# Finer row loads for the second image and finer-grained save semaphores in the attention phase

A Trainium2 kernel in raw Bass, reviewed for correctness before it was run.

## The reference

~~~python
import numpy as np
import jax
import jax.numpy as jnp
def _softmax(x, axis=-1):
    return jax.nn.softmax(x, axis=axis)
def _gelu(x):
    return jax.nn.gelu(x, approximate=True)
def _silu(x):
    return jax.nn.silu(x)
def _sigmoid(x):
    return jax.nn.sigmoid(x)
def _layernorm(x, axis=-1, eps=1e-05):
    m = jnp.mean(x, axis=axis, keepdims=True)
    v = jnp.var(x, axis=axis, keepdims=True)
    return (x - m) / jnp.sqrt(v + eps)
def _scatter_add(tgt, idx, src, axis=0):
    return tgt.at[idx].add(src)
def _segment_sum(src, seg, n):
    return jax.ops.segment_sum(src, seg, n)
kernel_name = 'mk_conv_preact_d2_conv_nhwc192_r2_d35baf'
def setup_inputs(seed: int=0):
    np.random.seed(seed)
    _w = jnp.asarray
    def _rec_inputs():
        import jax
        import jax.numpy as jnp
        _gk = jax.random.key(seed)
        x = -0.0002221 + 1 * jax.random.normal(jax.random.fold_in(_gk, 1), (2, 128, 128, 96), jnp.float32)
        return x
    x = _rec_inputs()
    def _L0_conv_setup():
        import jax, jax.numpy as jnp
        import numpy as np
        DN = ('NHWC', 'HWIO', 'NHWC')
        def _mdta(x, w_qkv, b_qkv, w_dw, b_dw, temperature, w_out, b_out):
            B, H, W, C = x.shape
            heads = temperature.shape[1]
            c = C // heads
            qkv = jax.lax.conv_general_dilated(x, w_qkv, (1, 1), 'SAME', dimension_numbers=DN) + b_qkv
            qkv = jax.lax.conv_general_dilated(qkv, w_dw, (1, 1), 'SAME', dimension_numbers=DN, feature_group_count=3 * C) + b_dw
            q, k, v = jnp.split(qkv, 3, axis=-1)
            def to_heads(t):
                return t.reshape(B, H * W, heads, c).transpose(0, 2, 3, 1)
            q, k, v = (to_heads(q), to_heads(k), to_heads(v))
            q = q / jnp.maximum(jnp.linalg.norm(q, axis=-1, keepdims=True), 1e-12)
            k = k / jnp.maximum(jnp.linalg.norm(k, axis=-1, keepdims=True), 1e-12)
            attn = jnp.einsum('bhcn,bhdn->bhcd', q, k) * temperature
            attn = jax.nn.softmax(attn, axis=-1)
            out = jnp.einsum('bhcd,bhdn->bhcn', attn, v)
            out = out.transpose(0, 3, 1, 2).reshape(B, H, W, C)
            out = jax.lax.conv_general_dilated(out, w_out, (1, 1), 'SAME', dimension_numbers=DN) + b_out
            return out
        key = jax.random.key(seed)
        ks = jax.random.split(key, 5)
        B, H, W, C = (2, 128, 128, 96)
        heads = 4
        x = jax.random.normal(ks[0], (B, H, W, C), dtype=jnp.float32)
        w_qkv = jax.random.normal(ks[1], (1, 1, C, 3 * C), dtype=jnp.float32) * 0.05
        b_qkv = jnp.zeros((3 * C,), dtype=jnp.float32)
        w_dw = jax.random.normal(ks[2], (3, 3, 1, 3 * C), dtype=jnp.float32) * 0.05
        b_dw = jnp.zeros((3 * C,), dtype=jnp.float32)
        temperature = jnp.ones((1, heads, 1, 1), dtype=jnp.float32)
        w_out = jax.random.normal(ks[3], (1, 1, C, C), dtype=jnp.float32) * 0.05
        b_out = jnp.zeros((C,), dtype=jnp.float32)
        return {'x': x, 'w_qkv': w_qkv, 'b_qkv': b_qkv, 'w_dw': w_dw, 'b_dw': b_dw, 'temperature': temperature, 'w_out': w_out, 'b_out': b_out}
    _L0_conv_all = _L0_conv_setup()
    _L0_conv_in = {k: v for k, v in _L0_conv_all.items() if k in ('w_qkv', 'b_qkv', 'w_dw', 'b_dw', 'temperature', 'w_out', 'b_out')}
    del _L0_conv_all
    def _L1_conv_setup():
        import jax, jax.numpy as jnp
        import numpy as np
        G = 16
        K = 3
        key = jax.random.key(seed)
        feature = jax.random.normal(key, (2, 64, 96, 96), dtype=jnp.float32)
        return {'feature': feature}
    _L1_conv_all = _L1_conv_setup()
    _L1_conv_in = {k: v for k, v in _L1_conv_all.items() if k in ()}
    del _L1_conv_all
    return {'x': x, 'L0_conv_w_qkv': _L0_conv_in['w_qkv'], 'L0_conv_b_qkv': _L0_conv_in['b_qkv'], 'L0_conv_w_dw': _L0_conv_in['w_dw'], 'L0_conv_b_dw': _L0_conv_in['b_dw'], 'L0_conv_temperature': _L0_conv_in['temperature'], 'L0_conv_w_out': _L0_conv_in['w_out'], 'L0_conv_b_out': _L0_conv_in['b_out']}
def reference(x, L0_conv_w_qkv, L0_conv_b_qkv, L0_conv_w_dw, L0_conv_b_dw, L0_conv_temperature, L0_conv_w_out, L0_conv_b_out):
    import jax
    import jax.numpy as jnp
    def _L0_conv_ref(x, w_qkv, b_qkv, w_dw, b_dw, temperature, w_out, b_out):
        import jax, jax.numpy as jnp
        import numpy as np
        DN = ('NHWC', 'HWIO', 'NHWC')
        def _mdta(x, w_qkv, b_qkv, w_dw, b_dw, temperature, w_out, b_out):
            B, H, W, C = x.shape
            heads = temperature.shape[1]
            c = C // heads
            qkv = jax.lax.conv_general_dilated(x, w_qkv, (1, 1), 'SAME', dimension_numbers=DN) + b_qkv
            qkv = jax.lax.conv_general_dilated(qkv, w_dw, (1, 1), 'SAME', dimension_numbers=DN, feature_group_count=3 * C) + b_dw
            q, k, v = jnp.split(qkv, 3, axis=-1)
            def to_heads(t):
                return t.reshape(B, H * W, heads, c).transpose(0, 2, 3, 1)
            q, k, v = (to_heads(q), to_heads(k), to_heads(v))
            q = q / jnp.maximum(jnp.linalg.norm(q, axis=-1, keepdims=True), 1e-12)
            k = k / jnp.maximum(jnp.linalg.norm(k, axis=-1, keepdims=True), 1e-12)
            attn = jnp.einsum('bhcn,bhdn->bhcd', q, k) * temperature
            attn = jax.nn.softmax(attn, axis=-1)
            out = jnp.einsum('bhcd,bhdn->bhcn', attn, v)
            out = out.transpose(0, 3, 1, 2).reshape(B, H, W, C)
            out = jax.lax.conv_general_dilated(out, w_out, (1, 1), 'SAME', dimension_numbers=DN) + b_out
            return out
        return _mdta(x, w_qkv, b_qkv, w_dw, b_dw, temperature, w_out, b_out)
    def _L1_conv_ref(feature):
        import jax, jax.numpy as jnp
        import numpy as np
        G = 16
        K = 3
        B, C, H, W = feature.shape
        Cg = C // G
        Hm, Wm = (H - K + 1, W - K + 1)
        L = Hm * Wm
        slices = [feature[:, :, ki:ki + Hm, kj:kj + Wm] for ki in range(K) for kj in range(K)]
        patches = jnp.stack(slices, axis=2)
        motif = patches.reshape(B, G, Cg * 9, L).reshape(B, G, 9, Cg, L)
        gram = jnp.einsum('bgjcl,bgjdl->bgjcd', motif, motif)
        sq = jnp.einsum('bgjcl,bgjcl->bgjc', motif, motif)
        d2 = sq[..., :, None] + sq[..., None, :] - 2.0 * gram
        eye = jnp.eye(Cg, dtype=bool)
        d2 = jnp.where(eye, jnp.inf, d2)
        nn_idx = jnp.argmin(d2, axis=-1)
        u_max = jnp.max(nn_idx, axis=-1)
        c_max = jnp.sum(nn_idx == u_max[..., None], axis=-1).astype(feature.dtype)
        motif_nn = jnp.take_along_axis(motif, u_max[..., None, None], axis=3)
        term = jnp.floor(motif * motif_nn * c_max[..., None, None] / Cg)
        batch_mask = (jnp.arange(B) != 0).astype(feature.dtype).reshape(B, 1, 1, 1, 1)
        out_ser = motif * batch_mask + term
        ser2 = out_ser.reshape(B, G, 9 * Cg, L).reshape(B, G, Cg, 9, Hm, Wm)
        out = jnp.zeros((B, G, Cg, H, W), feature.dtype)
        for k in range(K * K):
            ki, kj = (k // K, k % K)
            out = out.at[:, :, :, ki:ki + Hm, kj:kj + Wm].add(ser2[:, :, :, k])
        return out.reshape(B, C, H, W)
    def _gn(v, G=32, eps=1e-05):
        B_, H_, W_, C_ = v.shape
        g = v.reshape(B_, H_, W_, G, C_ // G)
        m = jnp.mean(g, axis=(1, 2, 4), keepdims=True)
        s = jnp.var(g, axis=(1, 2, 4), keepdims=True)
        return ((g - m) / jnp.sqrt(s + eps)).reshape(v.shape)
    def _ln_c(v, eps=1e-06):
        m = jnp.mean(v, axis=-1, keepdims=True)
        s = jnp.var(v, axis=-1, keepdims=True)
        return (v - m) / jnp.sqrt(s + eps)
    def _ln_t(v, eps=1e-05):
        m = jnp.mean(v, axis=-1, keepdims=True)
        s = jnp.var(v, axis=-1, keepdims=True)
        return (v - m) / jnp.sqrt(s + eps)
    def _to_tokens(v):
        B_, H_, W_, C_ = v.shape
        return v.reshape(B_, H_ * W_, C_)
    def _from_tokens(t, like):
        return t.reshape(like.shape)
    x = x + _L0_conv_ref(_gn(x), L0_conv_w_qkv, L0_conv_b_qkv, L0_conv_w_dw, L0_conv_b_dw, L0_conv_temperature, L0_conv_w_out, L0_conv_b_out)
    x = x + _L1_conv_ref(_gn(x))
    return x
_drawn_inputs = setup_inputs
def setup_inputs(seed=0):
    import zlib
    import numpy as np
    out = dict(_drawn_inputs(seed))
    spreads = {'L0_conv_b_qkv': (0.0, 0.289),
     'L0_conv_b_dw': (0.0, 0.1),
     'L0_conv_temperature': (1.0, 0.6),
     'L0_conv_b_out': (0.0, 0.1)}
    factors = {}
    for name, (base, spread) in spreads.items():
        noise = np.random.default_rng([zlib.crc32(name.encode()), seed]).standard_normal(out[name].shape)
        drawn = base * np.exp(spread * noise) if base else spread * noise
        out[name] = jnp.asarray(drawn.astype(out[name].dtype))
    for name, factor in factors.items():
        out[name] = (out[name] * factor).astype(out[name].dtype)
    return out
~~~

## The kernel before

This version passed the check below.

Parts that the change does not touch are left out, as marked.

~~~python
from contextlib import ExitStack
import concourse.bass as bass
from concourse import mybir
ALU = mybir.AluOpType
ACT = mybir.ActivationFunctionType
X = mybir.AxisListType.X
F32 = mybir.dt.float32
F16 = mybir.dt.float16
BF16 = mybir.dt.bfloat16
I32 = mybir.dt.int32
U32 = mybir.dt.uint32
P = 128
B, H, W, C = 2, 128, 128, 96
HEADS = 4
HC = C // HEADS
CV = C + 1
GN = 32
GC = C // GN
TAPS = [(dy, dx) for dy in range(3) for dx in range(3)]
WSCALE = 1024.0
PLANE = W * C
MG = 16
MC = 8
KK = 9
MR = MC * KK
HM, WM = W - 2, C - 2
ROUND = 1.5 * 2.0 ** 23
BIG = 1.0e30
TWO_ONES = 0x3C003C00
PADW = W + 2
XCR = C + 6
QROWS = 32
NQ = H // QROWS
CK = 3 * MC
CW = 5 * CK
HH = C // 2
SLOTS = 12
SLOT = 8 * PADW
WV = C + 64
V_TERMS = ((0, 2, ALU.subtract), (1, 2, ALU.add), (2, 1, ALU.subtract), (3, 1, ALU.subtract))
SLAB = 16
SLABS = H // SLAB
AHEAD_ROWS = 33
# ... lines 44 to 89 left out
def group_stats_root(nc, act, k, ps, mom, summed, rooted):
    act.wait_ge(summed, 2)
    nc.scalar.activation(mom[:, 1, :], ps[:, 1, :], ACT.Sqrt, bias=k["eps"][:, 0:1]).then_inc(rooted, 1)
def channel_moments(nc, dve, c, k, part, mom, mom_c, ps, ps_col, sems):
    group_stats(nc, dve, c, k["stats"], k["dev"], part, ps, mom, sems["stat_ready"], sems["stat_summed"],
                sems["stat_rooted"])
    c.then_wait(nc.vector.tensor_copy(mom_c[0:1].rearrange("p m (g j) -> p m g j", j=GC),
                                      mom[0:1].unsqueeze(3).to_broadcast([1, 2, GN, GC])))
    dve.sem_inc(sems["mom_row"], 1)
    dve.wait_ge(sems["mom_col"], 1)
    nc.vector.tensor_scalar(k["mom_t"][:, 0:1], ps_col[0:C, 0:1], -1.0, None, ALU.mult)
    c.then_wait(nc.vector.tensor_copy(k["mom_t"][:, 1:2], ps_col[0:C, 1:2]))
    dve.sem_inc(sems["mom_col"], 1)
def channel_moments_sums(nc, pe, k, part, mom_c, ps, ps_col, sems):
    group_stats_sums(nc, pe, k, part, ps, sems["stat_ready"], sems["stat_summed"])
    pe.wait_ge(sems["mom_row"], 1)
    for j in range(2):
        last = nc.tensor.matmul(ps_col[0:C, j:j + 1], mom_c[0:1, j, :], k["ident"][0:1, 0:1], start=True, stop=True)
    last.then_inc(sems["mom_col"], 1)
STACKS, STACKS_C = 4, 9
def stack_weights(eng, hi, lo, wa, wb, sem):
# ... lines 111 to 119 left out
def prepare(nc, k, ins, x, img, att_sems):
    BLOCK = 4 * C
    with ExitStack() as ctx:
        sb = lambda n, s, d: ctx.enter_context(nc.sbuf_tensor(n, s, d))
        psum = lambda n: ctx.enter_context(nc.psum_tensor(n, [P, 512], F32))
        sem = lambda n: ctx.enter_context(nc.semaphore(n))
# ... lines 126 to 153 left out
        IDENT, COMBINED, DIAG = 2, 6, 7
# ... lines 155 to 276 left out
                nc.scalar.activation(taps[:, :, 3 * i:3 * i + 3], dw_t[:, 0:2, u:KK:3], ACT.Copy, scale=WSCALE)
                nc.scalar.activation(k["taps_v"][:, 3 * i:3 * i + 3], dw_t[:, 2, u:KK:3], ACT.Copy, scale=WSCALE)
            nc.scalar.activation(w_t[:].rearrange("p h c -> p (h c)"), ps_t[0:C, 0:2 * CV], ACT.Copy).then_inc(made, 1)
            act.wait_ge(made, 2)
            act.wait_ge(zeroed, COMBINED)
            for t in range(12):
                last = nc.scalar.activation(diag_w[:, 0, t, :], k["ident"][0:C, 0:C], ACT.Identity,
                                            scale=taps[:, 0, t:t + 1])
                if t % 4 == 3:
                    last.then_inc(diag_a, 1)
            for j in range(6):
                h, g = divmod(j, 3)
                at = (slice(None), slice(4 * g, 4 * g + 4), slice(C * h, C * h + C))
                act.wait_ge(folded, j + 1)
                product = ps_w[j][0:CV, 0:BLOCK].rearrange("p (t o) -> p t o", o=C)
                nc.scalar.activation(wqk_hi[at], product, ACT.Copy)
                nc.scalar.activation(w_32[at], product, ACT.Copy).then_inc(rounded, 1)
            act.wait_ge(split, 6)
            stack_rest(act, wqk_hi, wqk_lo, k["wc"], stacked_c)
            group_stats_root(nc, act, k, sums, mom, att_sems["stat_summed"], att_sems["stat_rooted"])
        @block.tensor
        def _(pe):
            pe.wait_ge(zeroed, IDENT)
            pe.wait_ge(made, 1)
            rows = lambda n: k["ident"][0:n, 0:n]
            for h in range(3):
                of = w_aug[:, 2 * C:3 * C] if h == 2 else w_qk[:, C * h:C * h + C]
                nc.tensor.transpose(ps_t[0:C, CV * h:CV * h + CV], of, rows(CV))
            for h in range(3):
                of = dw[:, 2 * C:3 * C] if h == 2 else dw_qk[:, C * h:C * h + C]
                last = nc.tensor.transpose(dw_t[:, h, :], of, rows(KK + 1))
            last.then_inc(turned, 1)
            pe.wait_ge(made, 2)
            for j in range(6):
                h, g = divmod(j, 3)
                if h == 0:
                    pe.wait_ge(diag_a, g + 1)
                else:
                    pe.wait_ge(zeroed, DIAG)
                last = nc.tensor.matmul(ps_w[j][0:CV, 0:BLOCK], w_t[:, h, :],
                                        diag_w[:, h, 4 * g:4 * g + 4, :].rearrange("p t o -> p (t o)"), start=True,
                                        stop=(g != 1), skip_group_check=True)
                if g == 1:
                    for i in range(2):
                        last = nc.tensor.matmul(ps_w[j][0:CV, 3 * C * i:3 * C * i + C], last_c[:, :],
                                                b_mid[:, i, C * h:C * h + C], start=False, stop=True,
                                                skip_group_check=True)
                last.then_inc(folded, 1)
            channel_moments_sums(nc, pe, k, part, mom_c, sums, ps_col, att_sems)
ATT_SEMS = ("stat_ready", "stat_summed", "stat_rooted", "a_dve", "padded", "ones_in", "turned", "normed", "v0_made",
            "v_made", "hi_done", "lo_done", "mom_row", "mom_col", "conv_done", "s_made", "t_made", "d_made", "y_made",
            "qk_hi", "qk_lo", "gram_done", "gram_out", "att", "att_pe", "att_act", "wf_split", "pivot_in", "pivot_out",
            "outs", "o_s", "o_t", "o_a", "evac") \
    + ("rows_ready0", "rows_ready1", "parts_in0", "parts_in1", "parts_in2", "saved0", "saved1", "saved2",
       "dup_in0", "dup_in1", "dup_in2")
def attention(nc, b, k, x, img, shared, v_dram, x1_rows, x1_out, sems):
    UNITS = H // 4
    PAIRS = H // 2
    MOVES = 5
    AHEAD = 3
    RELOADS = 3
    AGAIN = list(range(16, UNITS - SLOTS)) + list(range(16))
    ORDER = list(range(24, UNITS)) + list(range(UNITS - SLOTS, 24)) + AGAIN
    CHUNKS = (3, 2, 0, 1)
    STRETCHES = ((0, 8), (8, 14), (14, 22), (22, UNITS))
    slot_out = [ORDER[n % SLOTS] % SLOTS for n in range(UNITS)]
    C2 = 2 * C
    with ExitStack() as ctx:
        sb = lambda n, s, d: ctx.enter_context(nc.sbuf_tensor(f"{n}{b}", s, d))
        psum = lambda n, s: ctx.enter_context(nc.psum_tensor(f"{n}{b}", s, F32))
        xa = shared[:, 0:SLOTS * SLOT].rearrange("p (s i x) -> p s i x", s=SLOTS, i=8)
        xb = sb("xb", [P, SLOTS, 8, PADW], F16)
        xc = sb("xc", [XCR, SLOTS, 8, PADW], F16)
        z = sb("z", [C, 18, W], F32)
        vt = sb("vt", [C, 2, 8, W], F32)
        low = sb("low", [C, 3, 8, PADW], F16)
        part = sb("part", [P, GN], F32)
        mom_t = k["mom_t"]
        side = sb("side", [P, 2, 2, C2], F32)
        td = sb("td", [P, 2, 2, C2], F32)
        y = sb("y_s", [P, 2, 2, C2], F32)
        qk = sb("qk", [P, 4, 2, 2 * C2], F16)
        gram = sb("gram", [C, 2, C2], F32)
        g_sum = sb("g_sum", [C, 2, C], F32)
        diag = sb("diag", [C, 2, C], F32)
        inv = sb("inv", [C, 3, 2], F32)
        sc = sb("sc", [HH, 2, HH], F32)
        small = sb("small", [HH, 5, 2], F32)
        probs = sb("probs", [HH, 2, C], F32)
        mix = sb("mix", [C, C], F32)
        dev_w = (y[:].rearrange("p s r o -> p (s r o)")[:, 0:20 * GN]
                 .rearrange("p (a g e) -> p a g e", a=2, g=GN))
        wfa, wfb = sb("wfa", [P, 12, C], F16), sb("wfb", [P, 12, C], F16)
        wfc = sb("wfc", [XCR, 4, C], F16)
        ps = [psum(f"ps_a{j}_", [P, 2, 512]) for j in range(2)]
        ps_g = psum("ps_g", [P, 512])
        ps_f = psum("ps_s", [P, 512])
        ps_s = ps_f[:, 0:2 * GN].rearrange("p (a g) -> p a g", g=GN)
        ps_w = psum("ps_w", [P, 2, 512])
        (stat_ready, stat_summed, stat_rooted, dve_own, padded, ones_in, turned, normed, v0_made, v_made, hi_done,
         lo_done, mom_row, mom_col, conv_done, s_made, t_made, d_made, y_made, qk_hi, qk_lo, gram_done, gram_out, att,
         att_pe, att_act, wf_split, pivot_in, pivot_out, outs, o_s, o_t, o_a, evac) = (sems[n] for n in ATT_SEMS[:34])
        rows_ready = [sems[f"rows_ready{j}"] for j in range(2)]
        parts_in = [sems[f"parts_in{j}"] for j in range(3)]
        dup_in = [sems[f"dup_in{j}"] for j in range(3)]
        saved = [sems[f"saved{j}"] for j in range(3)]
        spreads = [len(range(j, UNITS, 3)) for j in range(3)]
        in_slot = lambda t, s: t[:, s].rearrange("p i x -> p (i x)")
        flat = lambda t, u: in_slot(t, u % SLOTS)
        dram = lambda t, u: t[:, SLOT * u:SLOT * u + SLOT]
        def reloads_seen(m):
            r = (UNITS + m) % 3
            return 16 * MOVES * spreads[r] + 16 * RELOADS * (len(range(r, UNITS + m, 3)) - spreads[r])
        LINES = (1, 2, 0, 3)
        wide = (ps[1][:, 0, :], ps[1][:, 1, :], ps_w[:, 0, :], ps_w[:, 1, :])
        rest = (ps[0][:, 0, :], ps[0][:, 1, :], ps_g[:, :], ps_f[:, :])
        taps_of = lambda bank: bank[:, 0:3 * C].rearrange("p (t o) -> p t o", o=C)
        tail_of = lambda bank: bank[:, 3 * C:4 * C]
        PARTS = ((3, 32, 0, 32), (2, 32, 2, 32), (0, 32, 4, 32), (1, 16, 6, 16), (1, 16, 8, 16))
        rows_of = lambda u: slice(0 if u == 0 else 4 * u + 1, min(4 * u + 5, H))
        block = ctx.enter_context(nc.Block())
        @block.sync
        def _(sp):
            def load_stretch(j):
                if b == 0:
                    return
                if j >= 2:
                    sp.wait_ge(turned, STRETCHES[j - 2][1] + 1)
                rows = slice(rows_of(STRETCHES[j][0]).start, rows_of(STRETCHES[j][1] - 1).stop)
                sp.dma_start(img[:, rows, :], x[b][:, rows, :]).then_inc(rows_ready[j % 2], 16)
            def spread(u):
                sp.wait_ge(lo_done, u + 1)
                lo = lambda c, d: low[32 * c:32 * c + 32, u % 3].rearrange("p i x -> p (i x)")[:, d:SLOT]
                done = parts_in[u % 3]
                sp.dma_start(flat(xa, u)[C:P], lo(0, 0)).then_inc(done, 16)
                sp.dma_start(flat(xb, u)[C:P], lo(1, 0)).then_inc(done, 16)
                for dx in range(3):
                    sp.dma_start(flat(xc, u)[32 * dx:32 * dx + 32, 0:SLOT - dx], lo(2, dx)).then_inc(done, 16)
            def save(u):
                sp.wait_ge(parts_in[u % 3], 16 * MOVES * (u // 3 + 1))
                sp.wait_ge(dup_in[u % 3], 16 * (u // 3 + 1))
                for t, d, n in ((xa, v_dram[0], P), (xb, v_dram[1], P), (xc, v_dram[2], C)):
                    sp.dma_start(dram(d, u), flat(t, u)[0:n]).then_inc(saved[u // 8], 16)
            def reload(m):
                u, slot, done = AGAIN[m], slot_out[m], parts_in[(UNITS + m) % 3]
                sp.wait_ge(outs, 2 * m + 2)
                sp.wait_ge(done, reloads_seen(m))
                for t, d, n in ((xa, v_dram[0], P), (xb, v_dram[1], P), (xc, v_dram[2], C)):
                    sp.dma_start(in_slot(t, slot)[0:n], dram(d, u)).then_inc(done, 16)
            sp.dma_start(xc[C:XCR].rearrange("p s i x -> p s (i x)"),
                         k["ones_v"][:, :].unsqueeze(1).to_broadcast([6, SLOTS, SLOT])).then_inc(ones_in, 16)
            sp.wait_ge(padded, 2)
            for u in range(AHEAD):
                spread(u)
            load_stretch(1)
            for u in range(UNITS):
                if u == 2:
                    load_stretch(2)
                if u == 8:
                    load_stretch(3)
                if u + AHEAD < UNITS:
                    spread(u + AHEAD)
                if u < UNITS - SLOTS:
                    save(u)
            def store(j):
                q = CHUNKS[j]
                sp.wait_ge(evac, (j + 1) * (QROWS // 4))
                rows = slice(QROWS * q, QROWS * q + QROWS)
                sp.dma_start(x1_rows[:, QROWS * C * q:QROWS * C * (q + 1)],
                             img[:, rows, :].rearrange("p a c -> p (a c)")).then_inc(x1_out, 16)
            for m in range(len(AGAIN)):
                reload(m)
                if m % 8 == 7 and b == 0:
                    store(m // 8)
            if b == 0:
                for j in range(len(AGAIN) // 8, NQ):
                    store(j)
        @block.gpsimd
        def _(pool):
            nc.gpsimd.memset(z[:, 0, :], 0.0).then_inc(padded, 1)
            nc.gpsimd.memset(xc[0:C, :, 7, W:PADW], 0.0)
            for col in (0, W + 1):
                nc.gpsimd.memset(xa[0:C, :, :, col:col + 1], 0.0)
                last = nc.gpsimd.memset(low[:, :, :, col:col + 1], 0.0)
            last.then_inc(padded, 1)
            def v_terms(u, which):
                at, out = 4 * (u % 4), vt[:, u % 2].rearrange("p (j i) x -> p i j x", i=4)
                row = lambda d: z[:, at + d:at + d + 3:2, :]
                if 0 in which:
                    if u == UNITS - 1:
                        nc.gpsimd.memset(z[:, at + 5, :], 0.0).then_inc(padded, 1)
                        pool.wait_ge(padded, 3)
                    pool.wait_ge(normed, u + 2)
                    if u >= 2:
                        pool.wait_ge(lo_done, u - 1)
                for i, (p_, q_, op) in enumerate(V_TERMS):
                    if i in which:
                        last = nc.gpsimd.tensor_tensor(out[:, i], row(p_), row(q_), op)
                if 3 in which:
                    last.then_inc(v_made, 1)
            def even_sum(n):
                pool.wait_ge(s_made, n + 1)
                if n >= 2:
                    pool.wait_ge(y_made, n - 1)
                nc.gpsimd.tensor_tensor(td[:, n % 2, 0], side[:, n % 2, 0], side[:, n % 2, 1], ALU.add
                                        ).then_inc(t_made, 1)
            pool.wait_ge(padded, 2)
            for u in range(1, AHEAD + 1):
                v_terms(u, range(4))
            nc.gpsimd.memset(probs[:], 0.0)
            for n in range(PAIRS):
                even_sum(n)
                if n // 2 + 1 + AHEAD < UNITS:
# ... lines 490 to 498 left out
        def _(dve):
# ... lines 500 to 642 left out
            def part_stats(j, groups):
                q, rows = PARTS[j][:2]
                row = QROWS * q + (QROWS - rows if j == len(PARTS) - 1 else 0)
                for g in groups:
                    last = nc.vector.bn_stats(k["stats"][:, g, j, :], img[:, row:row + rows, GC * g:GC * g + GC])
# ... lines 648 to 658 left out
                c.then_wait(nc.vector.scalar_tensor_tensor(dev_w[:, 1, :, of], dev_w[:, 1, :, of],
                                                           float(rows * GC // 2), each(2), ALU.mult, ALU.add))
            def first_sums():
                c.then_wait(nc.vector.tensor_reduce(k["sums"][:, 0], dev_w[:, :, :, 0:6], X, ALU.add))
            def pivot_sum():
                c.then_wait(nc.vector.tensor_tensor(part[:, :], stat(0)[:, :, 0, 1], stat(0)[:, :, 1, 1], ALU.add))
                dve.sem_inc(pivot_in, 1)
            def pivot_copy():
                dve.wait_ge(pivot_out, 1)
                c.then_wait(nc.vector.tensor_scalar(k["pivot"][:, :], ps_s[:, 0, :], 0.5, None, ALU.mult))
            def share(n, first, steps, j):
                i = n - first
                if 0 <= i < steps:
                    groups = range(GN * i // steps, GN * (i + 1) // steps)
                    if i == 0:
                        dve.wait_ge(evac, min(first, 8 * (j + 1)))
                    last = part_stats(j, groups)
                    if i == steps - 1:
                        c.then_wait(last)
            for n in range(UNITS):
                outer_rows(n)
                if n > 0:
                    inner_rows(n - 1)
                share(n, 8, 8, 0)
                share(n, 16, 6, 1)
                share(n, 24, 5, 2)
                share(n, 28, 4, 3)
                if n == 16:
                    pivot_sum()
                if n == 18:
                    pivot_copy()
                if n == 20:
                    part_sums(0)
                if n == 22:
                    part_sums(1)
                if n == 29:
                    part_sums(2)
                if n == 30:
                    first_sums()
            inner_rows(UNITS - 1)
            dve.wait_ge(evac, UNITS)
            c.then_wait(part_stats(4, range(GN)))
            part_sums(3, 2)
            c.then_wait(nc.vector.tensor_reduce(k["sums"][:, 1], dev_w[:, :, :, 6:10], X, ALU.add))
        @block.scalar
        def _(act):
            def high(u):
                if u == 0:
                    act.wait_ge(v0_made, 1)
                else:
                    act.wait_ge(v_made, u)
                if u >= SLOTS:
                    act.wait_ge(conv_done, 4 * (u - SLOTS) + 4)
                    act.wait_ge(saved[(u - SLOTS) // 8], 16 * 3 * min(8, UNITS - SLOTS - (u - SLOTS) // 8 * 8))
                nc.scalar.activation(xa[0:C, u % SLOTS, :, 1:W + 1], vt[:, u % 2], ACT.Identity, scale=mom_t[:, 1:2]
                                     ).then_inc(hi_done, 1)
            def duplicate(u):
                act.wait_ge(hi_done, u + 1)
                act.dma_start(flat(xb, u)[0:C], flat(xa, u)[0:C]).then_inc(dup_in[u % 3], 16)
            def centred(rows, src):
                return nc.scalar.activation(z[:, rows, :].rearrange("p r x -> p (r x)"), src, ACT.Identity,
                                            bias=mom_t[:, 0:1])
            def norm(u):
                act.wait_ge(turned, u + 2)
                if u >= 4:
                    act.wait_ge(v_made, u - 3)
                s, at = u % 2, 4 * (u % 4) + 2
                n = 3 if u == UNITS - 1 else 4
                if u % 4 == 3 and n == 4:
                    centred(slice(0, 2), ps_w[0:C, s, 2 * W:4 * W])
                centred(slice(at, at + n), ps_w[0:C, s, 0:n * W]).then_inc(normed, 1)
            def inner(n):
                act.wait_ge(conv_done, 2 * n + 1)
                if n >= 2:
                    act.wait_ge(t_made, n - 1)
                    act.wait_ge(d_made, n - 1)
                nc.scalar.activation(side[:, n % 2], ps[n % 2][:, 1, 0:2 * C2].rearrange("p (r o) -> p r o", r=2),
                                     ACT.Copy).then_inc(s_made, 1)
            def qk_high(n):
                act.wait_ge(y_made, n + 1)
                if n >= 4:
                    act.wait_ge(gram_done, n - 3)
                nc.scalar.activation(qk[:, n % 4, :, 0:C2], y[:, n % 2], ACT.Copy).then_inc(qk_hi, 1)
            def lay_out(t):
                i, d = divmod(t, 3)
                by = k["taps_v"][:, t:t + 1]
                for to, of in ((k["wv_u"][:, t, 0:C], slice(0, C)), (k["wv_u"][:, t, C:WV], slice(0, WV - C)),
                               (k["wv_c"][:, i, 32 * d:32 * d + 32], slice(64, C))):
                    nc.scalar.activation(to, k["w_v"][:, of], ACT.Identity, scale=by)
            act.wait_ge(turned, 1)
            centred(slice(1, 2), ps_w[0:C, 1, 0:W]).then_inc(normed, 1)
            for u in range(3):
                norm(u)
            act.wait_ge(padded, 2)
            for u in range(AHEAD):
                high(u)
                duplicate(u)
                if u + 3 < AHEAD + 2:
                    norm(u + 3)
            for u in range(UNITS):
                inner(2 * u)
                if u + AHEAD < UNITS:
                    high(u + AHEAD)
                qk_high(2 * u)
                if u + AHEAD < UNITS:
                    duplicate(u + AHEAD)
                inner(2 * u + 1)
                if u + AHEAD + 2 < UNITS:
                    norm(u + AHEAD + 2)
                qk_high(2 * u + 1)
                if b == 0 and 4 <= u < 16:
                    lay_out(u - 4)
            act.wait_ge(gram_done, PAIRS + 1)
# ... lines 772 to 795 left out
        def _(pe):
            def rows_in(u):
                if b > 0:
                    j = sum(u >= end for _, end in STRETCHES)
                    pe.wait_ge(rows_ready[j % 2], 16 * (j // 2 + 1))
            def turn(u):
# ... lines 802 to 810 left out
            def conv(out, u, slot, j, lines, wa, wb, wc, ready=None):
                for i in lines:
                    mm = lambda a, w, first, end: nc.tensor.matmul(out(i), a, w, start=first, stop=end)
                    edge = (u == 0 and j == 0 and i == 0) or (u == UNITS - 1 and j == 1 and i == 3)
                    if ready is not None:
                        ready(i)
# ... lines 817 to 823 left out
            PLACE = ((0, 0), (1, 0), (1, 1), (0, 1))
            INNER, OUTER = (1, 2), (0, 3)
# ... lines 826 to 854 left out
            LAG = 2
            for u in range(UNITS):
                pe.wait_ge(parts_in[u % 3], 16 * MOVES * (u // 3 + 1))
                pe.wait_ge(dup_in[u % 3], 16 * (u // 3 + 1))
                for n in (2 * u, 2 * u + 1):
                    conv_qk(n)
                    if n % 2 == 0 and u + 3 + AHEAD < UNITS:
                        turn(u + 3 + AHEAD)
                    if n >= LAG:
# ... lines 864 to 922 left out
GRAM_SEMS = ("m_ready", "m_summed", "m_rooted", "m_dve", "m_set_up", "m_normed", "m_hi", "m_lo", "turned_h", "turned_l",
             "out_h", "out_l", "chunk_done", "f_out", "grams_out", "post_pe", "post_act", "picks", "picks_spread",
             "pick_pe", "grams_out2", "next_in", "next_stats", "lo_first", "sum_done", "sum_out0", "sum_out1")
def motif_grams(nc, b, k, img, shared, fc_ahead, x_after, f_dram, x1_rows, x1_out, att_sems, sems):
    CHUNK = 24
    COLS = CHUNK + 2
    PIECE = 12
    PIECES = C // PIECE
    HALF = PIECE // 2
    UNITS = C // 2
    PER_PIECE = PIECE // 2
    PER_CHUNK = CHUNK // 2
    SHARES = 9
    BLOCKS = 31
    XP = W + 2
    TCOLS = MG * COLS * CK
    LAG = 2
    with ExitStack() as ctx:
        sb = lambda n, s, d: ctx.enter_context(nc.sbuf_tensor(f"{n}{b}", s, d))
# ... lines 942 to 968 left out
        bank = [ctx.enter_context(nc.psum_tensor(f"ps_m{j}_{b}", [P, 512], F32)) for j in range(8)]
        acc, ps_hi, ps_lo = bank[0:4], bank[4:6], bank[6:8]
        ps_s, ps_t, ps_a = bank[7], bank[4:7], bank[0:2]
        (ready, summed, rooted, own, set_up, normed, hi_done, lo_done, turn_hi, turn_lo, out_hi, out_lo, chunk_done,
         f_out, gram_out, post_pe, post_act, picks, picks_spread, pick_pe, gram_out2, next_in,
         next_stats, lo_first, sum_done, *sum_out) = (sems[n] for n in GRAM_SEMS)
        SUM_ROWS, SUM_PART = 8, 16
        NORM_EVERY = 6 if b == 0 else 3
        SUM_FIRST = UNITS - 2 * (H // SUM_ROWS) + 1
        PER = 6
# ... lines 979 to 985 left out
        def places(u):
            q = min(u // PER_CHUNK, C // CHUNK - 1)
            at = [(q, 2 * u - CHUNK * q)]
            return ([(q - 1, CHUNK)] if u == PER_CHUNK * q and q > 0 else []) + at
        block = ctx.enter_context(nc.Block())
        @block.sync
# ... lines 992 to 1032 left out
        def _(act):
# ... lines 1034 to 1054 left out
            for u in range(UNITS):
                out(u)
                if u % PER_PIECE == PER_PIECE - 1 and u // PER_PIECE + 2 < PIECES:
                    high(u // PER_PIECE + 2)
            for j in (0, 2):
# ... lines 1060 to 1063 left out
            for j in range(3):
                n = min(PER, MG - PER * j)
                act.wait_ge(post_pe, j + 1)
                nc.scalar.activation(g_turn[:, PER * j:PER * j + n, :],
# ... lines 1068 to 1070 left out
        def _(pe):
# ... lines 1072 to 1082 left out
            def turn(u):
                if u == 0:
                    pe.wait_ge(set_up, 4 if b == 0 else 13)
                if u < PER_PIECE and u % (PER_PIECE // 2) == 0:
                    pe.wait_ge(hi_done, u // (PER_PIECE // 2) + 1)
                    pe.wait_ge(lo_first, u // (PER_PIECE // 2) + 1)
                if u >= PER_PIECE and u % PER_PIECE == 0:
                    pe.wait_ge(hi_done, u // PER_PIECE + 2)
                    pe.wait_ge(lo_done, u // PER_PIECE)
# ... lines 1092 to 1100 left out
            def first_need(m):
                q = min(m // 8, 3)
                return min(3 * m + 5, CHUNK * q + COLS - 1, C - 1) // 2
            def gram(m, groups=range(MG)):
                q = min(m // 8, 3)
                s, at = q % 2, 3 * m - CHUNK * q
                last = None
# ... lines 1108 to 1132 left out
            for u in range(UNITS):
                turn(u)
                while m < BLOCKS and first_need(m) <= u - LAG:
                    gram(m)
                    m += 1
# ... lines 1138 to 1171 left out
        def _(dve):
# ... lines 1173 to 1211 left out
            def next_share(u):
                q, at = divmod(u, PER_CHUNK)
                if x_after is not None and at < SHARES:
                    if u % PER_CHUNK == 0:
                        dve.wait_ge(next_in, 16 * (q + 1))
# ... lines 1217 to 1227 left out
            def sum_rows(t):
                q, at = t * SUM_ROWS // SUM_PART, t * SUM_ROWS % SUM_PART
                if t == 0:
                    dve.wait_ge(normed, PIECES + 1)
                if q >= 2 and at == 0:
                    dve.wait_ge(sum_out[q % 2], 16 * (q // 2))
                rows = [(0, SUM_ROWS, 2)]
# ... lines 1235 to 1255 left out
            for u in range(UNITS):
                if u % NORM_EVERY == 0 and u // NORM_EVERY + 2 < PIECES:
                    norm(u // NORM_EVERY + 2)
                out(u)
                next_share(u)
                if b > 0 and u >= SUM_FIRST and (u - SUM_FIRST) % 2 == 0:
                    sum_rows((u - SUM_FIRST) // 2)
            for j in (1, 3):
# ... lines 1264 to 1266 left out
            for j in range(3):
                n = min(PER, MG - PER * j)
                third = slice(PER * j, PER * j + n)
                dve.wait_ge(post_pe, 3 + j + 1)
# ... lines 1271 to 1281 left out
            c.then_wait(nc.vector.scalar_tensor_tensor(
                d2[:], blk[:], -2.0, ps_a[0][0:MR, 0:MG * MC].rearrange("p (g d) -> p g d", d=MC), ALU.mult, ALU.add))
            c.then_wait(nc.vector.tensor_reduce(mn[:, :], d2[:], X, ALU.min))
            c.then_wait(nc.vector.tensor_tensor(d2[:], d2[:], mn[:, :].unsqueeze(2).to_broadcast([MR, MG, MC]),
                                                ALU.is_equal))
            c.then_wait(nc.vector.tensor_tensor(tmp[:], iota8, d2[:], ALU.mult))
            c.then_wait(nc.vector.tensor_reduce(mn[:, :], tmp[:], X, ALU.min))
            dve.sem_inc(pick_pe, 1)
            dve.wait_ge(post_pe, 8)
# ... lines 1291 to 1316 left out
def motif_terms(nc, b, k, x, room, shared, fc_ahead, f_dram, out, gram_sems, att_sems):
    R = SLAB
    N = SLABS
    SLOTS = 4
    OUTS = 2
    NR = R + 2
    BR = 4
    HALF = NR // 2
    PRODS, RNDS = 4, 3
    with ExitStack() as ctx:
        sb = lambda n, s, d: ctx.enter_context(nc.sbuf_tensor(f"{n}{b}", s, d))
        sem = lambda n: ctx.enter_context(nc.semaphore(f"{n}{b}"))
# ... lines 1329 to 1347 left out
        acc = [ctx.enter_context(nc.psum_tensor(f"acc{s}_{b}", [P, R // BR, 512], F32)) for s in range(2)]
# ... lines 1349 to 1359 left out
        LAST = (N - 2, N - 1)
        after = {i: number[(i, KK - 1)] + 1 for i in range(N)}
        landings = lambda i: 16 * sum(1 if j < 2 else 2 for j in range(i % SLOTS, i + 1, SLOTS))
        last_row = lambda i: min(R * i + R - 1, HM - 1)
        def product_made(eng, n):
            eng.wait_ge(prod_p if on_pool[n] else prod_v, sum(p == on_pool[n] for p in on_pool[:n + 1]))
# ... lines 1366 to 1394 left out
        def _(sp):
# ... lines 1396 to 1400 left out
            for n, (i, sh) in enumerate(steps):
                if sh >= 1:
# ... lines 1403 to 1405 left out
                    sp.dma_start(near[MC - sh:P:MC, i % SLOTS, run(i)], near2[MC - sh:P:MC, i % SLOTS, run(i)]
                                 ).then_inc(moved[i % 2], 16)
                if sh == 5 and i + 2 < N:
                    if i >= 2:
                        product_made(sp, number[(i - 2, KK - 1)])
                        product_made(sp, number[(i - 2, KK - 2)])
                    load_rows(fc, f_dram, i + 2, fc_in)
                if sh == 4 and i == N - 2 and room is not None:
                    product_made(sp, number[(N - 3, KK - 1)])
                    rows = slice(0, AHEAD_ROWS)
                    sp.dma_start(room[:, rows, :], x[b + 1][:, rows, :]).then_inc(att_sems["rows_ready0"], 16)
                if sh == 7 and i in LAST:
                    sp.wait_ge(stored[i % OUTS], 16 * (i // OUTS))
                    sp.dma_start(done_rows[:, i % OUTS, :], out_p[:, R * i * C:(R * i + R) * C]).then_inc(last_rows, 16)
            for i in LAST:
                for h in range(2):
                    sp.wait_ge(out_ready, LAST[0] + 2 * (i - LAST[0]) + h + 1)
                    rows = slice((R * i + R // 2 * h) * C, (R * i + R // 2 * h + R // 2) * C)
                    sp.dma_start(out_p[:, rows], done_rows[:, i % OUTS, R // 2 * C * h:R // 2 * C * (h + 1)]
                                 ).then_inc(last_rows, 16)
            sp.wait_ge(last_rows, 16 * 3 * len(LAST))
            for j in range(OUTS):
                sp.wait_ge(stored[j], 16 * (N // OUTS - sum(i % OUTS == j for i in LAST)))
        @block.gpsimd
        def _(pool):
# ... lines 1431 to 1446 left out
            for n, (i, sh) in enumerate(steps):
                if sh in (1, 3, 5, 7) and i + 2 < N:
                    product_made(pool, n)
                    if sh == 1 and i + 2 == N - 1:
                        nc.gpsimd.memset(near[:, (i + 2) % SLOTS, R * C:NR * C], 0.0).then_inc(edged, 1)
                    h = sh // 2 % 2
                    gather(i + 2, sh // 4, part_run(i + 2, h), h)
                if i >= 2 and sh == 2:
                    add_out(i - 2)
                if on_pool[n]:
# ... lines 1457 to 1459 left out
        def _(dve):
# ... lines 1461 to 1483 left out
            LAG = 2
            for n in range(len(steps) + LAG):
                if n < len(steps) and not on_pool[n]:
                    product_inputs(dve, n)
                    product(nc.vector, n).then_inc(prod_v, 1)
                if n >= LAG:
                    overshoot(n - LAG)
            dve.wait_ge(last_rows, 16 * len(LAST))
            for i in LAST:
                dve.wait_ge(acc_done, after[i])
# ... lines 1494 to 1499 left out
        def _(act):
# ... lines 1501 to 1509 left out
            for n, (i, sh) in enumerate(steps):
# ... lines 1511 to 1518 left out
                nc.scalar.activation(rnd[:, n % RNDS], rnd_m[:, n % 2], ACT.Identity,
                                     bias=k["minus_round"][:, 0:1]).then_inc(rnd_done, 1)
                if i >= 2 and sh == 0:
                    finish(i - 2)
        @block.tensor
        def _(pe):
            for n, (i, sh) in enumerate(steps):
                dx = TAPS[sh][1]
                bank = acc[i % 2]
                if sh == 0:
                    if i == 0 and b + 1 < B:
                        channel_moments_sums(nc, pe, k, part, mom_c, next_sums, next_col, att_sems)
                    if i == 1 and b + 1 < B:
                        pe.wait_ge(att_sems["mom_col"], 2)
                    if i >= 2:
# ... lines 1534 to 1547 left out
def build(nc, x, w_qkv, b_qkv, w_dw, b_dw, temperature, w_out, b_out, out):
    f_dram = [nc.dram_tensor(f"f_planes{b}", (H, PLANE), F32).ap() for b in range(B)]
    v_dram = [[nc.dram_tensor(f"v_{n}{b}", (r, (H // 4 - SLOTS) * SLOT), F16).ap() for n, r in (("a", P), ("b", P), ("c", C))]
# ... lines 1551 to 1553 left out
    with ExitStack() as ctx:
        sb = lambda n, s, d: ctx.enter_context(nc.sbuf_tensor(n, s, d))
# ... lines 1556 to 1576 left out
        x1_out = ctx.enter_context(nc.semaphore("x1_out"))
        gram_sems = {n: ctx.enter_context(nc.semaphore(n)) for n in GRAM_SEMS}
        att_sems = {n: ctx.enter_context(nc.semaphore(n)) for n in ATT_SEMS}
        fc_ahead = ctx.enter_context(nc.semaphore("fc_ahead"))
        shared = sb("shared", [P, SLOTS * SLOT], F16)
        held = ExitStack()
        img = held.enter_context(nc.sbuf_tensor("img0", [P, H, C], F32))
        prepare(nc, k, ins, x, img, att_sems)
        for b in range(B):
# ... lines 1586 to 1589 left out
            img = held.enter_context(nc.sbuf_tensor(f"img{b + 1}", [P, H, C], F32)) if b + 1 < B else None
            motif_terms(nc, b, k, x, img, shared, fc_ahead, f_dram[b], out, gram_sems, att_sems)
_INS = ["x", "L0_conv_w_qkv", "L0_conv_b_qkv", "L0_conv_w_dw", "L0_conv_b_dw", "L0_conv_temperature",
        "L0_conv_w_out", "L0_conv_b_out"]
def kernel(**inputs):
# ... lines 1595 to 1600 left out
    for name in _INS:
        a = np.ascontiguousarray(inputs[name])
        arrays[f"in_{name}"] = a
        args.append(nc.dram_tensor(f"in_{name}", a.shape, my.dt.from_np(a.dtype), kind="ExternalInput").ap())
    out = nc.dram_tensor("out_0", (B, H, W, C), F32, kind="ExternalOutput").ap()
# ... lines 1606 to 1609 left out
~~~

## The change

The attention phase loads the second image's rows in stretches while earlier rows are being transposed, and it saves early value slots to DRAM before they are reused. The change replaces three long stretches after the first with two-unit stretches, each issued from the sync queue as an earlier one has been consumed, so the transposes wait for less data at a time. It also splits the save completion into five semaphores of four units each, so the scalar engine can overwrite a slot once a group of four has been saved rather than eight.

~~~diff
--- before.py
+++ after.py
@@ -326,9 +326,9 @@
 ATT_SEMS = ("stat_ready", "stat_summed", "stat_rooted", "a_dve", "padded", "ones_in", "turned", "normed", "v0_made",
             "v_made", "hi_done", "lo_done", "mom_row", "mom_col", "conv_done", "s_made", "t_made", "d_made", "y_made",
             "qk_hi", "qk_lo", "gram_done", "gram_out", "att", "att_pe", "att_act", "wf_split", "pivot_in", "pivot_out",
             "outs", "o_s", "o_t", "o_a", "evac") \
-    + ("rows_ready0", "rows_ready1", "parts_in0", "parts_in1", "parts_in2", "saved0", "saved1", "saved2",
+    + ("rows_ready0", "rows_ready1", "parts_in0", "parts_in1", "parts_in2", "saved0", "saved1", "saved2", "saved3", "saved4",
        "dup_in0", "dup_in1", "dup_in2")
 def attention(nc, b, k, x, img, shared, v_dram, x1_rows, x1_out, sems):
     UNITS = H // 4
     PAIRS = H // 2
@@ -337,9 +337,9 @@
     RELOADS = 3
     AGAIN = list(range(16, UNITS - SLOTS)) + list(range(16))
     ORDER = list(range(24, UNITS)) + list(range(UNITS - SLOTS, 24)) + AGAIN
     CHUNKS = (3, 2, 0, 1)
-    STRETCHES = ((0, 8), (8, 14), (14, 22), (22, UNITS))
+    STRETCHES = ((0, 8),) + tuple((u, u + 2) for u in range(8, UNITS, 2))
     slot_out = [ORDER[n % SLOTS] % SLOTS for n in range(UNITS)]
     C2 = 2 * C
     with ExitStack() as ctx:
         sb = lambda n, s, d: ctx.enter_context(nc.sbuf_tensor(f"{n}{b}", s, d))
@@ -378,9 +378,10 @@
          att_pe, att_act, wf_split, pivot_in, pivot_out, outs, o_s, o_t, o_a, evac) = (sems[n] for n in ATT_SEMS[:34])
         rows_ready = [sems[f"rows_ready{j}"] for j in range(2)]
         parts_in = [sems[f"parts_in{j}"] for j in range(3)]
         dup_in = [sems[f"dup_in{j}"] for j in range(3)]
-        saved = [sems[f"saved{j}"] for j in range(3)]
+        SAVES = 4
+        saved = [sems[f"saved{j}"] for j in range((UNITS - SLOTS) // SAVES)]
         spreads = [len(range(j, UNITS, 3)) for j in range(3)]
         in_slot = lambda t, s: t[:, s].rearrange("p i x -> p (i x)")
         flat = lambda t, u: in_slot(t, u % SLOTS)
         dram = lambda t, u: t[:, SLOT * u:SLOT * u + SLOT]
@@ -415,9 +416,9 @@
             def save(u):
                 sp.wait_ge(parts_in[u % 3], 16 * MOVES * (u // 3 + 1))
                 sp.wait_ge(dup_in[u % 3], 16 * (u // 3 + 1))
                 for t, d, n in ((xa, v_dram[0], P), (xb, v_dram[1], P), (xc, v_dram[2], C)):
-                    sp.dma_start(dram(d, u), flat(t, u)[0:n]).then_inc(saved[u // 8], 16)
+                    sp.dma_start(dram(d, u), flat(t, u)[0:n]).then_inc(saved[u // SAVES], 16)
             def reload(m):
                 u, slot, done = AGAIN[m], slot_out[m], parts_in[(UNITS + m) % 3]
                 sp.wait_ge(outs, 2 * m + 2)
                 sp.wait_ge(done, reloads_seen(m))
@@ -428,13 +429,12 @@
             sp.wait_ge(padded, 2)
             for u in range(AHEAD):
                 spread(u)
             load_stretch(1)
+            load_stretch(2)
             for u in range(UNITS):
-                if u == 2:
-                    load_stretch(2)
-                if u == 8:
-                    load_stretch(3)
+                if u % 2 == 0 and u // 2 + 3 < len(STRETCHES):
+                    load_stretch(u // 2 + 3)
                 if u + AHEAD < UNITS:
                     spread(u + AHEAD)
                 if u < UNITS - SLOTS:
                     save(u)
@@ -708,9 +708,9 @@
                 else:
                     act.wait_ge(v_made, u)
                 if u >= SLOTS:
                     act.wait_ge(conv_done, 4 * (u - SLOTS) + 4)
-                    act.wait_ge(saved[(u - SLOTS) // 8], 16 * 3 * min(8, UNITS - SLOTS - (u - SLOTS) // 8 * 8))
+                    act.wait_ge(saved[(u - SLOTS) // SAVES], 16 * 3 * SAVES)
                 nc.scalar.activation(xa[0:C, u % SLOTS, :, 1:W + 1], vt[:, u % 2], ACT.Identity, scale=mom_t[:, 1:2]
                                      ).then_inc(hi_done, 1)
             def duplicate(u):
                 act.wait_ge(hi_done, u + 1)
~~~

## The check

The check is the build for the chip, then a run in the instruction-level simulator with its race detector on. The run must end, and the outputs must be finite and agree with the reference within bounds. The ways it can end:

A. it passes
B. a data race: two accesses to the same memory (SBUF, PSUM or DRAM) that nothing orders, a PSUM bank conflict among them
C. a semaphore race: a wait that different increments can meet, or an increment or clear that is not ordered with a wait and can change what the wait sees
D. deadlock or hang: instructions wait on each other for ever, whether the build finds the cycle, the simulator stops, or the run times out
E. NaN or inf turns up in an output or on the way
F. wrong values: finite, but they differ from the reference by more than the check allows
G. a read of memory that was never written or still holds another tile's data, or an access out of bounds
H. the build refuses the kernel: no space, an operand or instruction that the hardware rules do not allow, or a check of the builder such as low-precision accumulation
I. the chip stops the program with an error

## The review, before the run

**Save semaphores.** `UNITS` is 32 and `SLOTS` is 12, so units 0 to 19 are saved. `SAVES = 4` gives five semaphores, matching the added `saved3` and `saved4`.
- Each group receives 4 units × 3 DMAs × 16 = 192, and `high(u)` waits for exactly `16 * 3 * SAVES` = 192. Only the complete group can reach that value, so DMA completion order does not matter.
- Unit u reuses the slot of u−12, which is always in group `(u - SLOTS) // SAVES`. Units 12 to 31 together wait on all five groups.
- The later `reload` therefore still follows every save through `hi_done`, the convolutions and `outs`.
- `high(12)` runs in scalar trip 9 and needs saves 0 to 3 from sync trips 0 to 3, so no cycle arises there.
- `ATT_SEMS[:34]` still names the same 34 semaphores, because the new names come after them. The reset between images is not shown. For the two added names it would matter only for late units of image 1.

**Row ranges and counts.** `STRETCHES` now has 13 entries: (0,8), (8,10), …, (30,32).
- Stretch 0 is rows 0 to 32, which matches `AHEAD_ROWS = 33`. Stretch 1 is rows 33 to 40, and the last one ends at row 128. There is no gap or overlap.
- `rows_in` maps units 8 and 9 to stretch 1, 10 and 11 to stretch 2, and so on. It waits for `16 * (j // 2 + 1)` on alternating semaphores.
- Each load of stretch j waits until stretch j−2 is transposed, so two loads never mix on one semaphore.

**Order on the sync queue, image 1.** This is the place that deserves the least trust. For b = 0, `load_stretch` returns at once, so only b = 1 is exposed.

`norm(u)` waits for `turned` at u + 2, so `turn(u)` brings the count to u + 2. The tensor loop issues `turn(u + 3 + AHEAD)`, which is `turn(u + 6)`, in trip u. Units 0 to 5 must therefore be turned before the loop. Each trip starts with `pe.wait_ge(parts_in[u % 3], 16 * MOVES * (u // 3 + 1))`.

- **Before the loop.** The sync queue issues `spread(0)` to `spread(2)`, then `load_stretch(1)`, which has no wait. `load_stretch(2)` waits for `turned` ≥ 9, which is `turn(7)` in tensor trip 1. That trip needs only `spread(0)` and `spread(1)`, and the `low` buffers are free through unit 5. This wait can be met.
- **Sync trip 0.** `load_stretch(u // 2 + 3)` is `load_stretch(3)`. It waits for `STRETCHES[1][1] + 1` = 11, which is `turn(9)`, issued in tensor trip 3.
- **Tensor trip 3.** It first waits for `parts_in[0]` ≥ 16·5·2 = 160. `spread(0)` supplied 80. The other 80 come from `spread(3)`.
- **Where `spread(3)` sits.** It is `spread(u + AHEAD)` in the same sync trip 0, after `load_stretch(3)` in program order.

So sync waits for `turn(9)`, the tensor engine waits for `spread(3)`, and sync cannot reach `spread(3)`. Nothing else adds to `parts_in[0]` at that point, since reloads come after this loop. The other engines then stall behind the convolutions.

In general, even trip u demands `turned` ≥ u + 11. That is `turn(u + 9)` in tensor trip u + 3, which needs the very `spread(u + 3)` queued behind the wait. The schedule asks for a whole trip too much.

The old code had room. At u = 2 it needed `turn(7)` with spreads through 4 already issued. At u = 8 it needed `turn(13)`, in tensor trip 7, with spreads through 10 issued.

**Other risks.** Shapes, dtypes, numerics and PSUM use are unchanged. Two more semaphores are small against the 256 on the core, of which some are reserved. Image 0 keeps correct ordering, so no race or bad value should appear before image 1 stalls.

Chances: A 3%, B 1%, C 1%, D 93%, E 0%, F 1%, G 0%, H 1%, I 0%.

Forecast: D

## The result

The version deadlocked.

~~~text
DeadlockException: Deadlock detected!
simulate(): machine quiescent with 6 timeline(s) still parked — deadlock:
  core 0 I-12547: parked on SemWait { wait: SyncWait { sync_type: semaphore, id: 134, ant_name: Some("turned"), wait_mode: sem_ge_imm, wait_value: Some(11), wait_reg: None }, receive_overhead_ns: 0 }
  core 0 I-13002: parked on SemWait { wait: SyncWait { sync_type: semaphore, id: 143, ant_name: Some("s_made"), wait_mode: sem_ge_imm, wait_value: Some(7), wait_reg: None }, receive_overhead_ns: 8 }
  core 0 I-13532: parked on SemWait { wait: SyncWait { sync_type: semaphore, id: 143, ant_name: Some("s_made"), wait_mode: sem_ge_imm, wait_value: Some(7), wait_reg: None }, receive_overhead_ns: 7 }
  core 0 I-13536: parked on DeviceAcquire { device: Engine { engine: DVE, component: WAIT_STAGE }, role: OTHER, parts: DeviceParts { mask: 65535, mode: 0 } }
  core 0 I-14756: parked on SemWait { wait: SyncWait { sync_type: semaphore, id: 142, ant_name: Some("conv_done"), wait_mode: sem_ge_imm, wait_value: Some(13), wait_reg: None }, receive_overhead_ns: 4 }
  core 0 I-15776: parked on SemWait { wait: SyncWait { sync_type: semaphore, id: 164, ant_name: Some("parts_in0"), wait_mode: sem_ge_imm, wait_value: Some(160), wait_reg: None }, receive_overhead_ns: 12 }
  Core 0: PE waits for SP, SP waits for PE.
  Core 0: PE is stuck at I-15776 (EventSemaphore, just before kernel.py:813): parts_in0 (Sem164) is 80 and must be >= 160. SP I-12549 (DMACopy, kernel.py:412) would add 16, but comes 1 instruction after I-12547, where SP is stuck; 70 more instructions would add to it.
  Core 0: SP is stuck at I-12547 (DMACopy, kernel.py:407): turned (Sem134) is 10 and must be >= 11. PE I-15811 (Matmult, kernel.py:808) would add 1, but comes 33 instructions after I-15776, where PE is stuck; 22 more instructions would add to it.
  Core 0: DVE is stuck at I-13532 (TensorTensor, kernel.py:518): s_made (Sem143) is 6 and must be >= 7. ACT I-14757 (Activation, kernel.py:735) would add 1, but comes 1 instruction after I-14756, where ACT is stuck; 57 more instructions would add to it.
  Core 0: PL is stuck at I-13002 (EventSemaphore, just before kernel.py:481): s_made (Sem143) is 6 and must be >= 7. ACT I-14757 (Activation, kernel.py:735) would add 1, but comes 1 instruction after I-14756, where ACT is stuck; 57 more instructions would add to it.
[cut]
~~~

## The repair

A later version passed the same check. Against the failing version:

~~~diff
--- before.py
+++ after.py
@@ -423,23 +423,21 @@
                 sp.wait_ge(outs, 2 * m + 2)
                 sp.wait_ge(done, reloads_seen(m))
                 for t, d, n in ((xa, v_dram[0], P), (xb, v_dram[1], P), (xc, v_dram[2], C)):
                     sp.dma_start(in_slot(t, slot)[0:n], dram(d, u)).then_inc(done, 16)
             sp.dma_start(xc[C:XCR].rearrange("p s i x -> p s (i x)"),
                          k["ones_v"][:, :].unsqueeze(1).to_broadcast([6, SLOTS, SLOT])).then_inc(ones_in, 16)
             sp.wait_ge(padded, 2)
             for u in range(AHEAD):
                 spread(u)
-            load_stretch(1)
-            load_stretch(2)
             for u in range(UNITS):
-                if u % 2 == 0 and u // 2 + 3 < len(STRETCHES):
-                    load_stretch(u // 2 + 3)
+                if u % 2 == 0 and u // 2 + 1 < len(STRETCHES):
+                    load_stretch(u // 2 + 1)
                 if u + AHEAD < UNITS:
                     spread(u + AHEAD)
                 if u < UNITS - SLOTS:
                     save(u)
             def store(j):
                 q = CHUNKS[j]
                 sp.wait_ge(evac, (j + 1) * (QROWS // 4))
                 rows = slice(QROWS * q, QROWS * q + QROWS)
                 sp.dma_start(x1_rows[:, QROWS * C * q:QROWS * C * (q + 1)],
~~~

## Why

**The fault.** `load_stretch` puts a wait in the sync queue before its DMA: `sp.wait_ge(turned, STRETCHES[j - 2][1] + 1)`. The change shortened the stretches and moved the calls for stretches 2 and 3 up. `load_stretch(2)` joined `load_stretch(1)` ahead of the loop, and even trip u then called `load_stretch(u // 2 + 3)` before `spread(u + AHEAD)`. Only image 1 is concerned, because for `b == 0` the function returns at once.

**Code order on sync.** In trip 0, `load_stretch(3)` stands first and `spread(3)` stands after it. The load waits for `STRETCHES[1][1] + 1` = 10 + 1 = 11.

**Code order on the tensor engine.** Trip u begins with `pe.wait_ge(parts_in[u % 3], 16 * MOVES * (u // 3 + 1))` and later calls `turn(u + 3 + AHEAD)`. By `norm`, which waits for `turned` at u + 2, `turn(u)` brings the count to u + 2. The value 11 therefore needs `turn(9)`, which is in trip 3. At the top of trip 3 stands a wait for `parts_in0` ≥ 16·5·2 = 160. `spread(0)` gave 80, and the next 80 come from `spread(3)`.

**The cycle.** Sync waits at `load_stretch(3)` for `turn(9)`. The tensor engine waits, before `turn(9)`, for `spread(3)`. `spread(3)` stands behind sync's own wait.

**The message agrees.** `turned` "is 10 and must be >= 11", so `turn(8)` of trip 2 was the last to finish. `parts_in0` "is 80 and must be >= 160". SP's missing DMA "comes 1 instruction after" the stuck one. After the missing matmul, "22 more instructions would add to" `turned`, which is the count of units 10 to 31.

The rest follows from this. ACT waits for `conv_done` ≥ 13, which is `inner(6)` (2·6 + 1), the first call of its trip 3. DVE and Pool wait for `s_made` ≥ 7, which that `inner(6)` would raise.

In general, even trip u asked for `turned` ≥ u + 11. That is `turn(u + 9)` in tensor trip u + 3, which needs `spread(u + 3)` from the same sync trip, below the wait.

**The repair.** It deletes the two loads before the loop and uses `load_stretch(u // 2 + 1)`.
- Trip 0 now loads stretch 1 with no wait.
- From trip 2 on, even trip u waits for `turned` ≥ u + 7. That is `turn(u + 5)` in tensor trip u − 1, which needs spreads only through u − 1.
- Sync has by then issued spreads through u + 2, so the wait has three spreads to spare.
- Data still comes in time: tensor trip t, for even t ≥ 2, turns unit t + 6 of stretch t/2, which is loaded in sync trip t − 2.
- Stretches 1 to 12 are loaded in trips 0 to 22.

This removes the cycle itself and does not merely quiet the report, and the version passed. The wait threshold stays as it was. It keeps two loads from being in flight on one of the two `rows_ready` semaphores, so deleting it would have been a different and unsafe cure (not run).

**Not at fault by themselves.** The finer `STRETCHES`, `SAVES = 4`, `saved3` and `saved4` and the new `saved` wait all remain in the passing version.

**Not settled.** Keeping the early schedule but placing each load after `spread(u + AHEAD)` meets the counts above, yet it is not run and has little slack. The body of `turn` is left out above, so its increment is inferred from `norm` and the tool's counts. Nothing shows whether the change saves time.

## On a chip

Yes, it would hang on a chip as well: the sync and tensor streams each block at a wait that only a later instruction of the other can meet, whatever the timing. The order of the code's lines shows this, and the Trainium skill's "Debugging Trainium Hangs" page names an unsatisfiable set of semaphore waits as a cause of hangs, which end in the execution timeout. It was not run on a chip.

## The review in hindsight

The review was right in letter and cause. The step that decided it was turning the threshold into a producer's trip and then looking for what that trip needs: "It waits for `STRETCHES[1][1] + 1` = 11, which is `turn(9)`, issued in tensor trip 3", followed by "It first waits for `parts_in[0]` ≥ 16·5·2 = 160" and "It is `spread(u + AHEAD)` in the same sync trip 0, after `load_stretch(3)` in program order." The tool reported the same three numbers: 11, 160 and 80.

It also cleared `load_stretch(2)` before the loop separately, and the run agrees, since `turned` had passed 9. Working the old schedule the same way showed how much slack had been there.

One phrase can be misread: "The schedule asks for a whole trip too much." It is right in tensor trips, since the load asks for trip u + 3 and the spreads issued by then reach trip u + 2. On the sync queue the missing spread is the next call in the same trip.

## What to carry to other kernels

When a change moves loads that wait on an in-order queue, turn each load's wait value into the loop trip of the engine that produces it, and list what that engine must wait for before that point. If any of it can come only from the same queue after the load, the two engines deadlock. Work the general trip as a formula: here even trip u needed `spread(u + 3)`, while only spreads through u + 2 had been issued. Count functions that return early for the first image on the later image, where their waits exist.
